# A change to a kernel

A Trainium2 kernel in raw Bass. Each change is traced through the code before it is run; then its result is given, and at the end why.

## The inputs

From the reference program:

~~~python
kernel_name = 'mk_recurrent_d1_jaxref_r4_831326'
_drawn_inputs = setup_inputs
def setup_inputs(seed: int=0):
    np.random.seed(seed)
    _w = jnp.asarray
    def _L0_attn_setup():
        import jax, jax.numpy as jnp
        import numpy as np
        from math import sqrt
        EMBED_DIM = 256
        NUM_HEADS = 16
        HEAD_DIM = EMBED_DIM // NUM_HEADS
        CAUSAL = True
        key = jax.random.key(seed)
        ks = jax.random.split(key, 5)
        B, S, E = (2, 512, EMBED_DIM)
        x = jax.random.normal(ks[0], (B, S, E), dtype=jnp.float32)
        scale = 1.0 / sqrt(E)
        Wq = jax.random.normal(ks[1], (E, E), dtype=jnp.float32) * scale
        Wk = jax.random.normal(ks[2], (E, E), dtype=jnp.float32) * scale
        Wv = jax.random.normal(ks[3], (E, E), dtype=jnp.float32) * scale
        Wo = jax.random.normal(ks[4], (E, E), dtype=jnp.float32) * scale
        return {'x': x, 'Wq': Wq, 'Wk': Wk, 'Wv': Wv, 'Wo': Wo}
    _L0_attn_in = _L0_attn_setup()
    def _L0_ffn_setup():
        import jax, jax.numpy as jnp
        import numpy as np
        DIM = 256
        HIDDEN = 768
        SCALE = 1.0 / 127.0
        def _dequant(w_int, dtype):
            return w_int.astype(dtype) * jnp.asarray(SCALE, dtype)
        key = jax.random.key(seed)
        k_x, k_g, k_u, k_d = jax.random.split(key, 4)
        x = jax.random.normal(k_x, (4, 512, DIM), dtype=jnp.float32)
        w_gate = jax.random.randint(k_g, (HIDDEN, DIM), -127, 128, dtype=jnp.int32)
        w_up = jax.random.randint(k_u, (HIDDEN, DIM), -127, 128, dtype=jnp.int32)
        w_down = jax.random.randint(k_d, (DIM, HIDDEN), -127, 128, dtype=jnp.int32)
        return {'x': x, 'w_gate': w_gate, 'w_up': w_up, 'w_down': w_down}
    _L0_ffn_in = _L0_ffn_setup()
    _d = {'L0_attn_x': _L0_attn_in['x'], 'L0_attn_Wq': _L0_attn_in['Wq'], 'L0_attn_Wk': _L0_attn_in['Wk'], 'L0_attn_Wv': _L0_attn_in['Wv'], 'L0_attn_Wo': _L0_attn_in['Wo'], 'L0_ffn_w_gate': _L0_ffn_in['w_gate'], 'L0_ffn_w_up': _L0_ffn_in['w_up'], 'L0_ffn_w_down': _L0_ffn_in['w_down']}
    _x0 = _d['L0_attn_x']
    _d['L0_attn_x'] = jax.random.normal(jax.random.fold_in(jax.random.key(seed), 1), (16, 512, 256), dtype=_x0.dtype)
    del _x0
    return _d
def setup_inputs(seed=0):
    import zlib
    import numpy as np
    out = dict(_drawn_inputs(seed))
    spreads = {}
    factors = {}
    for name, (base, spread) in spreads.items():
        noise = np.random.default_rng([zlib.crc32(name.encode()), seed]).standard_normal(out[name].shape)
        drawn = base * np.exp(spread * noise) if base else spread * noise
        out[name] = jnp.asarray(drawn.astype(out[name].dtype))
    for name, factor in factors.items():
        out[name] = (out[name] * factor).astype(out[name].dtype)
    return out
~~~

## The kernel

This version passes the check below.

~~~python
import concourse.bass as bass
from concourse import mybir
from contextlib import ExitStack
FP32, F32R, BF16, INT32 = mybir.dt.float32, mybir.dt.float32r, mybir.dt.bfloat16, mybir.dt.int32
ACT = mybir.ActivationFunctionType
ALU = mybir.AluOpType
AX = mybir.AxisListType
P = 128
B, S, E = 16, 512, 256
H = 16
D = E // H
F = 768
KT = E // P
FT = F // P
TT = S // P
PAIRS = H // 2
HALF = 2 * P
ROWS = 3 * D
MROW = ROWS
VW = D + 1
SCALE_W = 1.0 / 127.0
SCALE_S = 1.0 / D ** 0.5
EPS = 1e-5
MASKED = -3.0e38
SEG = [(0,), (1,), (2, 3)]
COUNT = dict(
    f_tr=KT, f_qk=4, f_v=2, f_gu=2 * FT, f_dn=TT, f_op=TT, f_mt=1, f_sm=44, f_st=48, f_pv=12,
    d_ln=3, d_rs=1, d_rc=2, d_xn=1, d_xh=KT, d_xl=KT, d_qh=4, d_ql=4, d_v=2, d_t=2 * FT, d_a=2 * FT, d_h=2 * FT,
    d_hh=2 * FT, d_hl=2 * FT, d_t2=TT, d_g=TT, d_y=TT, d_fin=TT, d_nmh=1, d_nml=1, d_sm=44, d_ex=48,
    d_mk=12, d_ov=4, d_on=2, d_oh=2, d_ol=2)
def maxima_banks():
    banks = []
    for first in (0, PAIRS // 2):
        for parity in (0, 1):
            for i, together in ((0, 4), (1, 2), (2, 1), (3, 1)):
                for j in range(first, first + PAIRS // 2, together):
                    banks.append((i, parity, range(j, j + together)))
    return banks
MAXIMA = maxima_banks()
def merge(a, b):
    out, ta, tb = [], sum(c for c, _ in a), sum(c for c, _ in b)
    i = j = 0
    ca = cb = 0.0
    while i < len(a) or j < len(b):
        if j >= len(b) or (i < len(a) and ca / ta <= cb / tb):
            ca += a[i][0]
            out.append(a[i])
            i += 1
        else:
            cb += b[j][0]
            out.append(b[j])
            j += 1
    return out
def attention_units():
    units = []
    for n in range(13):
        if n < 12:
            for c in range(4):
                units.append(((.22, .16, .22)[n % 3], ("st", 0, 4 * n + c)))
        if n:
            units.append(((1.0, .8, 1.0)[(n - 1) % 3], ("pv", 0, n - 1)))
        if n in (6, 7, 8, 10):
            units.append((0., ({6: "od", 7: "or", 8: "ob", 10: "on"}[n], 0, 0)))
    return units
def feed_forward_units(half, ahead):
    units = []
    for f in range(FT + 1):
        if f < FT:
            units.append((1.3, ("gu", ahead, half * FT + f)))
        if f:
            units.append((0., ("hs", ahead, half * FT + f - 1)))
    return units + [(2.0, ("dn", ahead, 2 * half + j)) for j in range(2)]
def next_batch_units():
    early = [(.5, ("tr", 1, 0)), (.5, ("tr", 1, 1)), (1.3, ("qk", 1, 0)), (1.3, ("qk", 1, 1)), (1.3, ("v", 1, 0)),
             (0., ("ls", 1, 0)), (1.3, ("qk", 1, 2)), (1.3, ("qk", 1, 3)), (1.3, ("v", 1, 1)), (0., ("ls", 1, 1)),
             (0., ("xc", 1, 0))]
    ffn = feed_forward_units(0, 1)
    maxima = [(.4, ("sm", 1, k)) for k in range(len(MAXIMA))]
    return early + ffn[:3] + merge(ffn[3:], maxima)
def schedule(last=True, current=True, following=True):
    second = feed_forward_units(1, 0)
    head = [(0., ("ld", 1, 0))] + second[:6]
    fill = [(0., ("ln", 1, 0)), (0., ("od", -1, 1))] + second[6:9] + [(0., ("or", -1, 1))] + second[9:12]
    fill += [(0., ("ob", -1, 1))] + second[12:] + [(0., ("on", -1, 1))] + next_batch_units()[:2]
    fill += [(.7, ("op", -1, j)) for j in range(TT)] + next_batch_units()[2:]
    units, n = [], 0
    for _, u in head + merge(attention_units(), fill) + [(0., ("mt", 1, 0))]:
        bank = None
        if u[0] in RELEASED:
            bank = n % 3
            n += 1
        if {-1: last, 0: current, 1: following}[u[1]]:
            units.append((*u, bank))
    return units
RELEASED = dict(tr="d_xl", qk="d_ql", v="d_v", gu="d_h", dn="d_g", op="d_y", mt="d_nml")
def build(nc, x, wqT, wkT, wvT, woT, wgT, wuT, wdT, out, scratch_qk, scratch_o, scratch_r):
    with ExitStack() as ctx:
        def sb(name, shape, dt=FP32):
            return ctx.enter_context(nc.sbuf_tensor(name, shape, dt))
        def bank(name):
            return ctx.enter_context(nc.psum_tensor(name, [P, 512], FP32))
        def sem(name):
            return ctx.enter_context(nc.semaphore(name))
        W = {w: [sb(f"w{w}_{part}", [P, k, n]) for part in ("hi", "lo")]
             for w, k, n in (("k", KT, E), ("q", KT, E), ("v", KT, E), ("g", KT, F), ("u", KT, F), ("d", FT, E), ("o", KT, E))}
        X = [sb(f"x{i}", [P, TT, E]) for i in range(2)]
        XIN = sb("x_in", [P, TT, E])
        XN = sb("xn", [P, TT, E])
        STATS = sb("stats", [P, TT, 6])
        MV = sb("mv", [P, TT, 2])
        VAR = sb("var", [P, TT])
        RSTD = sb("rstd", [P, TT])
        MINUS_HALF = sb("minus_half", [P, TT])
        XT = [sb(f"xt_{part}", [P, KT, S]) for part in ("hi", "lo")]
        QKP = [sb(f"qk_{part}", [P, 2, S]) for part in ("hi", "lo")]
        QS = [sb(f"q_stack{i}", [P, PAIRS, S]) for i in range(2)]
        KS = [sb(f"k_stack{i}", [P, PAIRS, S]) for i in range(2)]
        V = [sb(f"v{i}", [P, TT, H, VW]) for i in range(2)]
        MX = sb("row_max", [P, 64])
        NM = [sb(f"neg_max_{part}", [64, P]) for part in ("hi", "lo")]
        PR = sb("probs", [P, 2, 4, 512])
        O = sb("o", [P, 2, S])
        OC = sb("o_compact", [P, S])
        SUMS = sb("sums", [64, 64])
        RSUMS = sb("sum_reciprocals", [64, 64])
        RDEN = sb("o_reciprocals", [P, S])
        OT = [sb(f"o_{part}", [P, KT, S]) for part in ("hi", "lo")]
        T = sb("tanh", [P, 2, HALF])
        HF = sb("h", [P, 2, HALF])
        HT = [sb(f"h_{part}", [P, FT, HALF]) for part in ("hi", "lo")]
        T2 = sb("tanh_out", [P, E])
        GATES = sb("gates", [P, 2, TT, E])
        G = [GATES[:, i, :, :] for i in range(2)]
        Y = sb("y", [P, 2, E])
        IDF = sb("identity", [P, P])
        IDB = sb("identity_bf16", [P, P], BF16)
        MASK = sb("causal_mask", [P, 4, P], BF16)
        ZERO = sb("zeros", [P, 512], BF16)
        MISC = [bank(f"misc{i}") for i in range(3)]
        SMB = [bank(f"maxima{i}") for i in range(2)]
        STB = [bank(f"scores{i}") for i in range(2)]
        PVB = bank("values")
        sems = {name: sem(name) for name in COUNT}
        s_const, s_fixed, s_passed = sem("s_const"), sem("s_fixed"), sem("s_passed")
        s_w = {w: sem(f"s_w{w}") for w in W}
        c_wf, c_wh, c_wl = sem("c_wf"), sem("c_wh"), sem("c_wl")
        s_xc, s_sum, s_rst = sem("s_xc"), sem("s_sum"), sem("s_rst")
        s_x, s_out, s_m = sem("s_x"), sem("s_out"), sem("s_m")
        s_qkst = [sem(f"s_qkst{i}") for i in range(2)]
        s_stack = {w: sem(f"s_stack_{w}") for w in "kq"}
        s_ost = [sem(f"s_ost{i}") for i in range(2)]
        s_oc = [sem(f"s_oc{i}") for i in range(2)]
        def r(ap):
            return ap.bitcast(F32R)
        def nth(name, beta, k):
            return beta * COUNT[name] + k + 1
        def wait(e, s, value, apart=False):
            if isinstance(value, int) and value <= 0:
                return
            e.wait_ge(s, value)
            if (apart or e is nc.sync) and not isinstance(value, int):
                e.sem_inc(s_passed, 1)
        def after(e, name, beta, k, apart=False):
            wait(e, sems[name], nth(name, beta, k), apart)
        def signal(ins, name):
            ins.then_inc(sems[name], 1)
        def parts_product(dst, lhs, rhs, start, stop):
            todo = [(0, 0), (0, 1), (1, 0)]
            for j, (a, b) in enumerate(todo):
                last = nc.tensor.matmul(dst, r(lhs[a]), r(rhs[b]), start=start and j == 0, stop=stop and j == 2)
            return last
        def u_ld(en, e, beta, par, k, bank, prev):
            if en == "sp":
                after(e, "d_xn", beta - 1, 0)
                wait(e, s_xc, 16 * beta)
                e.dma_start(XIN[:], x[beta].rearrange("(t p) e -> p t e", p=P)).then_inc(s_x, 16)
        def u_xc(en, e, beta, par, k, bank, prev):
            if en == "sp":
                wait(e, s_out, 32 * (beta - 1))
                wait(e, s_x, 16 * (beta + 1))
                e.dma_start(X[par][:], XIN[:]).then_inc(s_xc, 16)
        def u_ln(en, e, beta, par, k, bank, prev):
            if en == "dve":
                wait(e, s_x, 16 * (beta + 1))
                for t in range(TT):
                    last = e.bn_stats(STATS[:, t, :], XIN[:, t, :])
                signal(last, "d_ln")
                after(e, "d_ln", beta, 0, apart=True)
                for t in range(TT):
                    last = e.bn_aggr(MV[:, t, :], STATS[:, t, :])
                signal(last, "d_ln")
                after(e, "d_ln", beta, 1)
                signal(e.tensor_scalar_add(VAR[:], MV[:, :, 1], EPS), "d_ln")
                after(e, "d_rs", beta, 0)
                after(e, "f_tr", beta - 1, KT - 1)
                for t in range(TT):
                    last = e.tensor_scalar(XN[:, t, :], XIN[:, t, :], MV[:, t, 0:1], RSTD[:, t:t + 1],
                                           ALU.subtract, ALU.mult)
                signal(last, "d_xn")
            elif en == "pool":
                after(e, "d_ln", beta, 2)
                signal(e.tensor_tensor(RSTD[:], VAR[:], MINUS_HALF[:], ALU.pow), "d_rs")
        def u_tr(en, e, beta, par, k, bank, prev):
            if en == "pe":
                after(e, "d_xn", beta, 0)
                prev(e)
                for t in range(TT):
                    last = e.transpose(bank[:, t * P:(t + 1) * P], XN[:, t, k * P:(k + 1) * P], IDF[:])
                signal(last, "f_tr")
            elif en == "act":
                after(e, "f_tr", beta, k)
                signal(e.activation(r(XT[0][:, k, :]), bank[:], ACT.Copy), "d_xh")
            elif en == "dve":
                after(e, "d_xh", beta, k)
                signal(e.tensor_tensor(r(XT[1][:, k, :]), bank[:], XT[0][:, k, :], ALU.subtract), "d_xl")
        def u_qk(en, e, beta, par, k, bank, prev):
            w, m = "kkqq"[k], k % 2
            if en == "pe":
                after(e, "d_xl", beta, KT - 1)
                prev(e)
                for t in range(KT):
                    last = parts_product(bank[:], [part[:, t, m * P:(m + 1) * P] for part in W[w]],
                                         [part[:, t, :] for part in XT], t == 0, t == KT - 1)
                signal(last, "f_qk")
            elif en == "act":
                after(e, "f_qk", beta, k)
                wait(e, s_qkst[m], 64 * beta + 32 * (k // 2))
                signal(e.activation(r(QKP[0][:, m, :]), bank[:], ACT.Copy), "d_qh")
            elif en == "dve":
                after(e, "d_qh", beta, k)
                signal(e.tensor_tensor(r(QKP[1][:, m, :]), bank[:], QKP[0][:, m, :], ALU.subtract), "d_ql")
            elif en == "sp":
                wait(e, s_stack[w], 96 * beta)
                after(e, "d_ql", beta, k)
                for part in range(2):
                    e.dma_start(scratch_qk[k // 2, part, m * P:(m + 1) * P, :], QKP[part][:, m, :])\
                     .then_inc(s_qkst[m], 16)
        def u_ls(en, e, beta, par, k, bank, prev):
            if en == "sp":
                for m in range(2):
                    wait(e, s_qkst[m], 64 * beta + 32 * (k + 1))
                stack, order = ((KS[par], (0, 0, 1)), (QS[par], (0, 1, 0)))[k]
                for slot, part in enumerate(order):
                    rows = scratch_qk[k, part].rearrange("(pair parity d) s -> parity d pair s", parity=2, d=D)
                    for parity in range(2):
                        at = 64 * parity + D * slot
                        e.dma_start(stack[at:at + D, :, :], rows[parity]).then_inc(s_stack["kq"[k]], 16)
        def u_v(en, e, beta, par, k, bank, prev):
            if en == "pe":
                prev(e)
                for j in range(2):
                    t = 2 * k + j
                    for kt in range(KT):
                        last = parts_product(bank[:, j * E:(j + 1) * E], [part[:, kt, t * P:(t + 1) * P] for part in XT],
                                             [part[:, kt, :] for part in W["v"]], kt == 0, kt == KT - 1)
                signal(last, "f_v")
            elif en == "act":
                after(e, "f_v", beta, k)
                for j in range(2):
                    last = e.activation(V[par][:, 2 * k + j, :, 0:D],
                                        bank[:, j * E:(j + 1) * E].rearrange("p (h d) -> p h d", d=D), ACT.Copy)
                signal(last, "d_v")
        def u_gu(en, e, beta, par, k, bank, prev):
            half, f = divmod(k, FT)
            slot = k % 2
            if en == "pe":
                prev(e)
                for j, w in enumerate("gu"):
                    for kt in range(KT):
                        last = parts_product(bank[:, j * HALF:(j + 1) * HALF],
                                             [part[:, kt, f * P:(f + 1) * P] for part in W[w]],
                                             [part[:, kt, half * HALF:(half + 1) * HALF] for part in XT],
                                             kt == 0, kt == KT - 1)
                signal(last, "f_gu")
            elif en == "act":
                after(e, "f_gu", beta, k)
                after(e, "d_h", beta, k - 2)
                signal(e.activation(T[:, slot, :], bank[:, 0:HALF], ACT.Tanh, scale=0.5 * SCALE_W), "d_t")
            elif en == "dve":
                after(e, "d_t", beta, k)
                signal(e.scalar_tensor_tensor(out=T[:, slot, :], in0=T[:, slot, :], scalar=1.0, in1=bank[:, 0:HALF],
                                              op0=ALU.add, op1=ALU.mult), "d_a")
                after(e, "d_a", beta, k)
                after(e, "d_hl", beta, k - 2)
                signal(e.scalar_tensor_tensor(out=HF[:, slot, :], in0=bank[:, HALF:2 * HALF],
                                              scalar=0.5 * SCALE_W * SCALE_W, in1=T[:, slot, :],
                                              op0=ALU.mult, op1=ALU.mult), "d_h")
        def u_hs(en, e, beta, par, k, bank, prev):
            f, slot = k % FT, k % 2
            if en == "act":
                after(e, "d_h", beta, k)
                signal(e.activation(r(HT[0][:, f, :]), HF[:, slot, :], ACT.Copy), "d_hh")
            elif en == "pool":
                after(e, "d_hh", beta, k)
                signal(e.tensor_tensor(r(HT[1][:, f, :]), HF[:, slot, :], HT[0][:, f, :], ALU.subtract), "d_hl")
        def u_dn(en, e, beta, par, k, bank, prev):
            half, j = divmod(k, 2)
            if en == "pe":
                after(e, "d_hl", beta, half * FT + FT - 1)
                prev(e)
                for f in range(FT):
                    last = parts_product(bank[:, 0:E], [part[:, f, j * P:(j + 1) * P] for part in HT],
                                         [part[:, f, :] for part in W["d"]], f == 0, f == FT - 1)
                signal(last, "f_dn")
            elif en == "act":
                after(e, "f_dn", beta, k)
                after(e, "d_g", beta, k - 1)
                signal(e.activation(T2[:], bank[:, 0:E], ACT.Tanh, scale=0.5 * SCALE_W), "d_t2")
            elif en == "dve":
                after(e, "d_t2", beta, k)
                signal(e.scalar_tensor_tensor(out=G[par][:, k, :], in0=T2[:], scalar=1.0, in1=bank[:, 0:E],
                                              op0=ALU.add, op1=ALU.mult), "d_g")
        def u_sm(en, e, beta, par, k, bank, prev):
            i, parity, pairs = MAXIMA[k]
            keys, n = P * (i + 1), len(pairs)
            low = 64 * parity
            scores = SMB[k % 2][:, 0:n * keys].rearrange("p (n t) -> p n t", n=n)
            if en == "pe":
                if k == 0:
                    for w in "kq":
                        wait(e, s_stack[w], 96 * (beta + 1))
                after(e, "d_sm", beta, k - 2)
                for j, pair in enumerate(pairs):
                    nc.tensor.matmul(scores[:, j, :], r(QS[par][low:low + ROWS, pair, i * P:(i + 1) * P]),
                                     r(KS[par][low:low + ROWS, pair, 0:keys]), start=j == 0, stop=False,
                                     skip_group_check=True)
                last = nc.tensor.matmul(scores[:, :, i * P:keys], IDB[:], MASK[:, 0:n, :], start=False, stop=True,
                                        skip_group_check=True)
                signal(last, "f_sm")
            elif en == "dve":
                after(e, "f_sm", beta, k)
                at = parity * 32 + pairs[0] * 4 + i
                signal(e.tensor_reduce(MX[:, at:at + 4 * (n - 1) + 1:4], scores, axis=AX.X, op=ALU.max), "d_sm")
        def u_mt(en, e, beta, par, k, bank, prev):
            if en == "pe":
                prev(e)
                after(e, "d_sm", beta, len(MAXIMA) - 1, apart=True)
                signal(e.transpose(bank[0:64, 0:P], MX[:], IDF[:]), "f_mt")
            elif en == "act":
                after(e, "f_mt", beta, 0)
                wait(e, s_m, 64 * beta)
                signal(e.activation(r(NM[0][:]), bank[0:64, 0:P], ACT.Copy, scale=-1.0), "d_nmh")
            elif en == "dve":
                after(e, "d_nmh", beta, 0)
                signal(e.scalar_tensor_tensor(out=r(NM[1][:]), in0=bank[0:64, 0:P], scalar=-1.0, in1=NM[0][:],
                                              op0=ALU.mult, op1=ALU.subtract), "d_nml")
            elif en == "sp":
                after(e, "d_nml", beta, 0)
                for parity in range(2):
                    for part in range(2):
                        row = 64 * parity + MROW + part
                        e.dma_start(QS[par][row:row + 1, :, :].rearrange("o a (i s) -> o (a i) s", i=TT),
                                    NM[part][32 * parity:32 * parity + 32, :]).then_inc(s_m, 16)
        def segment_offsets(seg):
            at = 0
            for j in SEG[seg]:
                yield j, at, S - j * P
                at += S - j * P
        def u_st(en, e, beta, par, k, bank, prev):
            g, rest = divmod(k, 12)
            seg, c = divmod(rest, 4)
            n = 3 * g + seg
            head = 4 * g + c
            low, pair = 64 * (head % 2), head // 2
            width = sum(w for _, _, w in segment_offsets(seg))
            if en == "pe":
                if k == 0:
                    wait(e, s_m, 64 * (beta + 1))
                after(e, "d_ex", beta, k - 2)
                for j, at, w in segment_offsets(seg):
                    last = nc.tensor.matmul(STB[k % 2][:, at:at + w], r(KS[par][low:low + ROWS + 2, pair, j * P:(j + 1) * P]),
                                            r(QS[par][low:low + ROWS + 2, pair, j * P:S]), start=True, stop=True)
                signal(last, "f_st")
            elif en == "act":
                if c == 0:
                    after(e, "f_pv", beta, n - 2)
                after(e, "f_st", beta, k)
                signal(e.activation(PR[:, n % 2, c, 0:width], STB[k % 2][:, 0:width], ACT.Exp, scale=SCALE_S), "d_ex")
            elif en == "pool" and c == 3:
                after(e, "d_ex", beta, k, apart=True)
                tiles = len(SEG[seg])
                diag = PR[:, n % 2, :, :].rearrange("p c (b s) -> p c b s", s=HALF)[:, :, 0:tiles, 0:P]
                signal(e.affine_select(out=diag, in_=diag, compare_op=ALU.is_ge, fill=0.0, base=0,
                                       pattern=[[0, 4], [0, tiles], [1, P]], channel_multiplier=-1), "d_mk")
        def u_pv(en, e, beta, par, k, bank, prev):
            g, seg = divmod(k, 3)
            if en == "pe":
                if k == 0:
                    after(e, "d_v", beta, 1)
                if seg == 0:
                    after(e, "d_ov", beta, g - 1)
                after(e, "d_mk", beta, k)
                for j, at, w in segment_offsets(seg):
                    for c in range(4):
                        last = nc.tensor.matmul(PVB[32 * c:32 * c + VW, j * P:S], V[par][:, j, 4 * g + c, :],
                                                PR[:, k % 2, c, at:at + w], start=j == 0, stop=j == TT - 1)
                signal(last, "f_pv")
            elif en == "act" and seg == 2:
                wait(e, s_ost[g % 2], 32 * beta + 16 * (g // 2))
                after(e, "f_pv", beta, k)
                signal(e.activation(O[:, g % 2, :], PVB[:], ACT.Copy), "d_ov")
            elif en == "sp" and seg == 2:
                wait(e, s_oc[g // 2], 32 * beta)
                after(e, "d_ov", beta, g)
                e.dma_start(scratch_o[g * P:(g + 1) * P, :], O[:, g % 2, :]).then_inc(s_ost[g % 2], 16)
        def heads8(k):
            return scratch_o[k * 2 * P:(k + 1) * 2 * P, :].rearrange("(h r) s -> h r s", r=32)
        def u_od(en, e, beta, par, k, bank, prev):
            if en == "sp":
                for m in range(2):
                    wait(e, s_ost[m], 32 * beta + 16 * (k + 1))
                after(e, "d_ol", beta, k - 1)
                e.dma_start(SUMS[:], heads8(k)[:, D, :].rearrange("h (a s) -> h a s", s=64)).then_inc(s_sum, 16)
                e.dma_start(OC[:], heads8(k)[:, 0:D, :]).then_inc(s_oc[k], 16)
        def u_or(en, e, beta, par, k, bank, prev):
            if en == "dve":
                wait(e, s_sum, 32 * beta + 16 * (k + 1))
                signal(e.reciprocal(RSUMS[:], SUMS[:]), "d_rc")
            elif en == "sp":
                after(e, "d_rc", beta, k)
                e.dma_start(scratch_r[k].rearrange("h (a s) -> (h a) s", s=64), RSUMS[:]).then_inc(s_rst, 16)
        def u_ob(en, e, beta, par, k, bank, prev):
            if en == "sp":
                wait(e, s_rst, 32 * beta + 16 * (k + 1))
                e.dma_start(RDEN[:], scratch_r[k].rearrange("h (o s) -> h o s", o=1).to_broadcast([8, D, S])).then_inc(s_oc[k], 16)
        def u_on(en, e, beta, par, k, bank, prev):
            if en == "pool":
                wait(e, s_oc[k], 32 * (beta + 1))
                signal(e.tensor_tensor(OC[:], OC[:], RDEN[:], ALU.mult), "d_on")
            elif en == "act":
                after(e, "d_on", beta, k)
                signal(e.activation(r(OT[0][:, k, :]), OC[:], ACT.Copy), "d_oh")
            elif en == "dve":
                after(e, "d_oh", beta, k)
                signal(e.tensor_tensor(r(OT[1][:, k, :]), OC[:], OT[0][:, k, :], ALU.subtract), "d_ol")
        def u_op(en, e, beta, par, k, bank, prev):
            if en == "pe":
                after(e, "d_ol", beta, 1)
                prev(e)
                for kt in range(KT):
                    last = parts_product(bank[:, 0:E], [part[:, kt, k * P:(k + 1) * P] for part in OT],
                                         [part[:, kt, :] for part in W["o"]], kt == 0, kt == KT - 1)
                signal(last, "f_op")
            elif en == "dve":
                after(e, "f_op", beta, k)
                after(e, "d_fin", beta, max(k - 2, -1))
                signal(e.scalar_tensor_tensor(out=Y[:, k % 2, :], in0=bank[:, 0:E], scalar=0.5 * SCALE_W, in1=G[par][:, k, :],
                                              op0=ALU.mult, op1=ALU.mult), "d_y")
            elif en == "pool":
                after(e, "d_y", beta, k)
                if k == 0:
                    wait(e, s_xc, 16 * (beta + 1))
                signal(e.tensor_tensor(X[par][:, k, :], Y[:, k % 2, :], X[par][:, k, :], ALU.add), "d_fin")
            elif en == "sp" and k % 2:
                after(e, "d_fin", beta, k)
                e.dma_start(out[beta].rearrange("(t p) e -> p t e", p=P)[:, k - 1:k + 1, :],
                            X[par][:, k - 1:k + 1, :]).then_inc(s_out, 16)
        UNIT = dict(ld=u_ld, ln=u_ln, tr=u_tr, qk=u_qk, ls=u_ls, v=u_v, gu=u_gu, hs=u_hs, dn=u_dn, sm=u_sm,
                    mt=u_mt, st=u_st, pv=u_pv, od=u_od, ob=u_ob, on=u_on, op=u_op, xc=u_xc)
        UNIT["or"] = u_or
        def step(en, e, b, parity, units, users):
            for kind, ahead, k, n in units:
                def prev(e, n=n):
                    if n in users:
                        last, last_ahead, last_k = users[n]
                        after(e, RELEASED[last], b + last_ahead, last_k)
                UNIT[kind](en, e, b + ahead, (parity + ahead) % 2, k, None if n is None else MISC[n], prev)
                if n is not None:
                    users[n] = (kind, ahead, k)
            return {n: (kind, ahead - 1, k) for n, (kind, ahead, k) in users.items()}
        def run(en, e):
            users = step(en, e, -1, 1, schedule(last=False, current=False), {})
            if en in ("act", "sp"):
                wait(e, c_wl, len(W))
            users = step(en, e, 0, 0, schedule(last=False), users)
            with e.Fori(0, (B - 2) // 2) as pair:
                b = 2 * pair + 1
                after_one = step(en, e, b, 1, schedule(), dict(users))
                step(en, e, b + 1, 0, schedule(), after_one)
            users = step(en, e, B - 1, 1, schedule(following=False), users)
            step(en, e, B, 0, schedule(current=False, following=False), users)
        stage_p = PR[:].rearrange("p a b c -> p (a b c)")
        stage_g = GATES[:].rearrange("p a t e -> p (a t e)")
        WEIGHTS = [
            ("k", wkT, stage_p[:, 0:512], 0), ("q", wqT, stage_p[:, 512:1024], 0), ("v", wvT, stage_p[:, 1024:1536], 0),
            ("g", wgT, stage_p[:, 1536:3072], 0), ("u", wuT, stage_g[:, 0:1536], 0),
            ("o", woT, stage_p[:, 3072:3584], 0), ("d", wdT, stage_p[:, 0:1536], 3)]
        print("SBUF left", nc.sbuf_bytes_remaining)
        block = ctx.enter_context(nc.Block())
        @block.gpsimd
        def _(e):
            e.memset(IDF[:], 0.0).then_inc(s_const, 1)
            e.memset(IDB[:], 0.0).then_inc(s_const, 1)
            e.memset(MASK[:], 0.0).then_inc(s_const, 1)
            e.memset(ZERO[:], 0.0).then_inc(s_const, 1)
            e.memset(MINUS_HALF[:], -0.5).then_inc(s_const, 1)
            e.wait_ge(s_const, 5)
            for m in (IDF, IDB):
                e.affine_select(out=m[:], in_=m[:], compare_op=ALU.not_equal, fill=1.0, base=0,
                                pattern=[[-1, P]], channel_multiplier=1).then_inc(s_const, 1)
            e.affine_select(out=MASK[:], in_=MASK[:], compare_op=ALU.is_ge, fill=MASKED, base=0,
                            pattern=[[0, 4], [-1, P]], channel_multiplier=1).then_inc(s_const, 1)
            for stack in KS:
                e.memset(stack[:], 1.0).then_inc(s_const, 1)
            for v in V:
                e.memset(v[:], 1.0).then_inc(s_const, 1)
            run("pool", e)
        @block.sync
        def _(e):
            for w, src, stage, free in WEIGHTS:
                wait(e, c_wl, free)
                dst = stage if src.dtype == FP32 else stage.bitcast(INT32)
                e.dma_start(dst.rearrange("p (t n) -> p t n", t=src.shape[0] // P),
                            src.rearrange("(t p) n -> p t n", p=P)).then_inc(s_w[w], 16)
            e.wait_ge(s_const, 12)
            run("sp", e)
            e.wait_ge(s_out, 32 * B)
        @block.scalar
        def _(e):
            for n, (w, src, stage, _) in enumerate(WEIGHTS):
                if src.dtype == FP32:
                    e.wait_ge(s_w[w], 16)
                else:
                    e.wait_ge(c_wf, "gud".index(w) + 1)
                e.activation(r(W[w][0][:]).rearrange("p t n -> p (t n)"), stage, ACT.Copy).then_inc(c_wh, 1)
            e.wait_ge(s_const, 12)
            run("act", e)
        @block.vector
        def _(e):
            for n, (w, src, stage, _) in enumerate(WEIGHTS):
                e.wait_ge(s_w[w], 16)
                if src.dtype != FP32:
                    e.tensor_copy(stage, stage.bitcast(INT32)).then_inc(c_wf, 1)
                e.wait_ge(c_wh, n + 1)
                e.tensor_tensor(r(W[w][1][:]).rearrange("p t n -> p (t n)"), stage,
                                W[w][0][:].rearrange("p t n -> p (t n)"), ALU.subtract).then_inc(c_wl, 1)
            run("dve", e)
        @block.tensor
        def _(e):
            e.wait_ge(s_const, 12)
            nc.tensor.matmul(PVB[:], ZERO[:, 0:P], ZERO[:], start=True, stop=True).then_inc(s_fixed, 1)
            e.wait_ge(c_wl, len(W))
            run("pe", e)
_IN = [("x", "L0_attn_x"), ("wqT", "L0_attn_Wq"), ("wkT", "L0_attn_Wk"), ("wvT", "L0_attn_Wv"), ("woT", "L0_attn_Wo"),
       ("wgT", "L0_ffn_w_gate"), ("wuT", "L0_ffn_w_up"), ("wdT", "L0_ffn_w_down")]
def kernel(**inputs):
    import numpy as np
    import concourse.bacc as bacc
    from concourse.bass_utils import run_bass_kernel_spmd
    nc = bacc.Bacc("TRN2", target_bir_lowering=False, num_devices=1, dynamic_dma_scratch_size=1024)
    arrays, args = {}, []
    for name, source in _IN:
        a = np.asarray(inputs[source])
        a = np.ascontiguousarray(a if name == "x" else a.T)
        arrays[name] = a
        args.append(nc.dram_tensor(name, a.shape, mybir.dt.from_np(a.dtype), kind="ExternalInput").ap())
    out = nc.dram_tensor("out", [B, S, E], FP32, kind="ExternalOutput").ap()
    scratch_qk = nc.dram_tensor("scratch_qk", [2, 2, E, S], FP32).ap()
    scratch_o = nc.dram_tensor("scratch_o", [H * 32, S], FP32).ap()
    scratch_r = nc.dram_tensor("scratch_r", [KT, 8, S], FP32).ap()
    build(nc, *args, out, scratch_qk, scratch_o, scratch_r)
    r = run_bass_kernel_spmd(nc, [arrays], core_ids=[0])
    return r.results[0]["out"]
~~~

## The check

Each version is built for the chip and then run in the instruction-level simulator with its race detector on. The run must end, and the outputs must be finite and agree with the reference within bounds. A version can fail by a data race, a semaphore race, a deadlock, NaN or inf, wrong values, a read of memory that it has not written, or a refusal by the build. The simulator fills memory that was never written with NaN and refuses most reads of bytes that still belong to an earlier tile. The race detector takes semaphore waits and drains, with what follows from them, as order. Queue order serves between TensorE's matmuls and transposes, except in the row-tile case below; on another engine it does not order a compute instruction's write after an earlier compute instruction's read, whatever the distance. It also counts as data races, when nothing orders them, two engines on one PSUM bank and 32-partition quadrant, reads included; two matmuls from different row tiles of one tiling mode into one bank and quadrant; and two Pool instructions in which different Q7 cores both read or both write the same 16 partitions, the cores being counted from each operand's start partition. A wait on an engine's compute instruction covers its earlier compute instructions. Most reads of SBUF or PSUM bytes last written under another tensor's name are refused, padding included.

## Change 1, to the kernel above

~~~diff
--- before.py
+++ after.py
@@ -62,29 +62,27 @@
         if n in (6, 7, 8, 10):
             units.append((0., ({6: "od", 7: "or", 8: "ob", 10: "on"}[n], 0, 0)))
     return units
-def feed_forward_units(half, ahead):
+def gated(ahead, first, last):
     units = []
-    for f in range(FT + 1):
-        if f < FT:
-            units.append((1.3, ("gu", ahead, half * FT + f)))
-        if f:
-            units.append((0., ("hs", ahead, half * FT + f - 1)))
-    return units + [(2.0, ("dn", ahead, 2 * half + j)) for j in range(2)]
-def next_batch_units():
-    early = [(.5, ("tr", 1, 0)), (.5, ("tr", 1, 1)), (1.3, ("qk", 1, 0)), (1.3, ("qk", 1, 1)), (1.3, ("v", 1, 0)),
-             (0., ("ls", 1, 0)), (1.3, ("qk", 1, 2)), (1.3, ("qk", 1, 3)), (1.3, ("v", 1, 1)), (0., ("ls", 1, 1)),
-             (0., ("xc", 1, 0))]
-    ffn = feed_forward_units(0, 1)
+    for k in range(first, last):
+        units.append((1.3, ("gu", ahead, k)))
+        if k > 0:
+            units.append((0., ("hs", ahead, k - 1)))
+    return units
+def schedule(last=True, current=True, following=True):
+    def one(kind, ahead, k, cost=0.):
+        return [(cost, (kind, ahead, k))]
+    fill = one("ld", 1, 0) + one("od", -1, 1) + gated(0, 8, 10) + one("or", -1, 1) + one("la", 1, 0)
+    fill += gated(0, 10, 11) + one("ob", -1, 1) + gated(0, 11, 12) + one("lb", 1, 0) + one("hs", 0, 11)
+    fill += one("tr", 1, 0, .5) + one("tr", 1, 1, .5) + one("on", -1, 1)
+    fill += one("qk", 1, 0, 1.3) + one("qk", 1, 1, 1.3) + one("ls", 1, 0) + one("dn", 0, 2, 2.) + one("qk", 1, 2, 1.3)
+    fill += one("qk", 1, 3, 1.3) + one("ls", 1, 1) + one("dn", 0, 3, 2.) + one("v", 1, 0, 1.3) + one("v", 1, 1, 1.3)
+    fill += [u for j in range(TT) for u in one("op", -1, j, .7)] + one("xc", 1, 0) + gated(1, 0, 2)
     maxima = [(.4, ("sm", 1, k)) for k in range(len(MAXIMA))]
-    return early + ffn[:3] + merge(ffn[3:], maxima)
-def schedule(last=True, current=True, following=True):
-    second = feed_forward_units(1, 0)
-    head = [(0., ("ld", 1, 0))] + second[:6]
-    fill = [(0., ("ln", 1, 0)), (0., ("od", -1, 1))] + second[6:9] + [(0., ("or", -1, 1))] + second[9:12]
-    fill += [(0., ("ob", -1, 1))] + second[12:] + [(0., ("on", -1, 1))] + next_batch_units()[:2]
-    fill += [(.7, ("op", -1, j)) for j in range(TT)] + next_batch_units()[2:]
+    ffn = gated(1, 2, 6) + one("hs", 1, 5) + one("dn", 1, 0, 2.) + one("dn", 1, 1, 2.)
+    fill += merge(maxima, ffn) + one("mt", 1, 0) + one("gu", 1, 6, 1.3) + gated(1, 7, 8)
     units, n = [], 0
-    for _, u in head + merge(attention_units(), fill) + [(0., ("mt", 1, 0))]:
+    for _, u in merge(attention_units(), fill):
         bank = None
         if u[0] in RELEASED:
             bank = n % 3
@@ -179,7 +177,7 @@
                 wait(e, s_out, 32 * (beta - 1))
                 wait(e, s_x, 16 * (beta + 1))
                 e.dma_start(X[par][:], XIN[:]).then_inc(s_xc, 16)
-        def u_ln(en, e, beta, par, k, bank, prev):
+        def u_la(en, e, beta, par, k, bank, prev):
             if en == "dve":
                 wait(e, s_x, 16 * (beta + 1))
                 for t in range(TT):
@@ -191,15 +189,17 @@
                 signal(last, "d_ln")
                 after(e, "d_ln", beta, 1)
                 signal(e.tensor_scalar_add(VAR[:], MV[:, :, 1], EPS), "d_ln")
+            elif en == "pool":
+                after(e, "d_ln", beta, 2)
+                signal(e.tensor_tensor(RSTD[:], VAR[:], MINUS_HALF[:], ALU.pow), "d_rs")
+        def u_lb(en, e, beta, par, k, bank, prev):
+            if en == "dve":
                 after(e, "d_rs", beta, 0)
                 after(e, "f_tr", beta - 1, KT - 1)
                 for t in range(TT):
                     last = e.tensor_scalar(XN[:, t, :], XIN[:, t, :], MV[:, t, 0:1], RSTD[:, t:t + 1],
                                            ALU.subtract, ALU.mult)
                 signal(last, "d_xn")
-            elif en == "pool":
-                after(e, "d_ln", beta, 2)
-                signal(e.tensor_tensor(RSTD[:], VAR[:], MINUS_HALF[:], ALU.pow), "d_rs")
         def u_tr(en, e, beta, par, k, bank, prev):
             if en == "pe":
                 after(e, "d_xn", beta, 0)
@@ -455,7 +455,7 @@
                 after(e, "d_fin", beta, k)
                 e.dma_start(out[beta].rearrange("(t p) e -> p t e", p=P)[:, k - 1:k + 1, :],
                             X[par][:, k - 1:k + 1, :]).then_inc(s_out, 16)
-        UNIT = dict(ld=u_ld, ln=u_ln, tr=u_tr, qk=u_qk, ls=u_ls, v=u_v, gu=u_gu, hs=u_hs, dn=u_dn, sm=u_sm,
+        UNIT = dict(ld=u_ld, la=u_la, lb=u_lb, tr=u_tr, qk=u_qk, ls=u_ls, v=u_v, gu=u_gu, hs=u_hs, dn=u_dn, sm=u_sm,
                     mt=u_mt, st=u_st, pv=u_pv, od=u_od, ob=u_ob, on=u_on, op=u_op, xc=u_xc)
         UNIT["or"] = u_or
         def step(en, e, b, parity, units, users):
@@ -485,7 +485,6 @@
             ("k", wkT, stage_p[:, 0:512], 0), ("q", wqT, stage_p[:, 512:1024], 0), ("v", wvT, stage_p[:, 1024:1536], 0),
             ("g", wgT, stage_p[:, 1536:3072], 0), ("u", wuT, stage_g[:, 0:1536], 0),
             ("o", woT, stage_p[:, 3072:3584], 0), ("d", wdT, stage_p[:, 0:1536], 3)]
-        print("SBUF left", nc.sbuf_bytes_remaining)
         block = ctx.enter_context(nc.Block())
         @block.gpsimd
         def _(e):
~~~

### Trace

1. The diff, hunk by hunk.
 - `feed_forward_units`/`next_batch_units` become `gated`; `schedule` is rewritten. It touches issue order on all engines, MISC bank rotation (`n % 3`), and, among others, the buffers XT, HT, T, HF, XIN, XN, GATES, X, QKP, OC, OT, MX, QS and KS.
 - `u_ln` is split into `u_la` (stats, VAR, pool RSTD) and `u_lb` (XN).
 - UNIT gets `la`, `lb`. The `print` is removed. No new memory, semaphore or shape.

2. Unit coverage. For batch b+1, step b gives gu 0..7: `gated(1,0,2)`, `gated(1,2,6)`, gu 6, `gated(1,7,8)`. The hs are 0 (k=1), 1..4 (k=2..5), explicit 5, then 6 (k=7). The next step gives gu 8..11 with hs 7 (k=8), 8, 9, 10, then explicit hs 11. So 12 gu and 12 hs, in order: hs 5 precedes dn 0, dn 1. dn 0,1 run in step b with ahead 1; dn 2,3 with ahead 0. COUNT matches: f_gu 12, f_dn 4, d_hl 12. Signal order within each name stays increasing, tr 0,1, qk 0..3, v 0,1, sm 0..43, op 0..3.

3. HT overwriting: HT has FT=6 slots, `f = k % FT`. hs 6 writes slot 0 (act `r(HT[0][:, f, :])`, pool `HT[1]`) while dn 0 and dn 1 read all six. The hs 6 act unit waits only `after(e, "d_h", beta, k)`. d_h 6 comes from dve after d_t 6, from act after f_gu 6. PE issues gu 6 after dn 1 (order: dn 0, dn 1, mt, gu 6). PE signals of f_gu 6 cover earlier PE instructions, so dn 1's reads are done. Closed: f_gu 6 → d_t 6 → d_h 6 → d_hh 6 → d_hl 6. The act wait is transitive. Next batch hs 0 writes slot 0 while dn 2,3 of the old batch read slots. In the new fill, dn 0,3 precedes `gated(1,0,2)` on PE, so f_gu 0 of the new batch covers dn 3. Closed.

4. XT overwriting: tr 0 of batch b+1 writes XT by act after f_tr. Readers of XT for batch b on PE: qk, v, gu 0..11. gu 11 of ahead 0 precedes tr in the fill, so f_tr covers gu 11's matmuls. d_xh follows f_tr, d_xl follows d_xh. Closed. XN: lb waits f_tr of beta−1.

5. Gate buffer: `G[par][:, k, :]`. dn 2,3 (beta b, par) write G[par][2:4]; op of beta b−1 reads G[1−par]. dn 0,1 of beta b+1 writes G[1−par][0:2] after op of b−1 has read it on dve: dve dn 0's d_g waits d_t2; the reads by op are on the same engine, earlier. Write after read on DVE needs semaphore order: op j → d_y → pool → d_fin. dve op 2 waits d_fin 0 and op 3 waits d_fin 1, covering d_y 0 and 1, whose reads are G[0], G[1]. dn 0 writes slot 0, dn 1 slot 1. Closed. Slots 2,3 of the same par are next written in step b+1 by dn 2 of beta b+1; f_gu/d_t2 chain: the MISC bank release `prev` waits `d_y` for op's bank before a later PE unit, and all later dve work hangs on PE. Closed: d_y 3 is awaited by the third RELEASED unit after it.

6. MISC rotation. RELEASED units per full step: gu 8..11 (4), tr 2, qk 4, dn 2, v 2, op 4, gu 0..7 (8), dn 2, mt 1 = 29. 29 mod 3 = 2, but n restarts at 0 each step; `users` carries the last user per bank, with ahead shifted. `Fori` uses `dict(users)` of step 0; the users at the end of any step are the last three, n=26,27,28: mt (n=26), gu 6 (27), gu 7 (28). They exist in every step with following=True, so banks 2,0,1 agree across iterations. Assigned before filtering, so banks are stable. The release test by `prev`: gu 8 takes bank 0, whose last user is gu 6 → d_h 6. gu's release d_h is the last bank reader (in1 of second op). v's release d_v: act reads only. Fine.

7. Does the first step's filter matter? Step −1 keeps only ahead 1: ld, la, lb, tr, qk, ls, v, xc, gu 0..7, hs 0..6, sm, dn 0, dn 1, mt. Fine; units with ahead 0 for beta 0 gu 8.. follow in step 0. Step B−1 drops following; step B has ahead −1 only: od 1, or, ob, on 1, op.

8. Deadlock check by engine order. u_od k=1 (ahead −1) is early; od 0, or 0, ob 0, on 0 inside attention at n=6,7,8,10. `u_od` on sp waits `s_ost[m] ≥ 32beta+32`, from pv g=2,3 in the previous step: fine. sp order: ld first waits `d_xn` beta−1 and `s_xc 16*beta`: xc of beta earlier on sp. Fine. `od` sp waits `d_ol` beta, k−1 = on 0: previous step. `or` dve waits s_sum. la dve waits s_x. lb waits d_rs from pool's la. Pool order: hs 7.. before la; pool hs 8 waits d_hh 8, from act d_h 8, dve gu 8. Order in the fill: gu 8, hs 7, gu 9, hs 8, or, la, gu 10, hs 9: each engine follows the same order, and each unit depends only on earlier units. dve `u_gu` k waits `d_hl` k−2: hs k−2 is before gu k? gu 8 needs hs 6: earlier. gu 6 needs hs 4, gu 7 needs hs 5: earlier. act `d_h` k−2 fine. dn 0 waits d_hl 5: hs 5 listed just before. dn 2 waits d_hl 11: hs 11 listed before. op needs d_ol 1 from `on`. All same linear order, so no cycle; the pool mask unit st c=3 and pv follow it too.

9. xc on sp: `wait s_out 32*(beta−1)`, needs all of op of beta−2 = ahead −1 in this step, with beta = b+1: s_out ≥ 32b means batches 0..b−1 out. op sp of ahead −1 is batch b−1, listed before xc. Closed. XIN: ld of beta+1 waits s_xc 16*(beta+1) and d_xn. op pool waits `s_xc 16*(beta+1)` for beta=b−1: X[par] of that batch loaded earlier. Good. XIN read by xc versus ld fine; la reads XIN on dve and d_xn covers it.

10. Statistics reuse: la of beta writes STATS, MV, VAR on dve. Earlier readers: MV by lb of beta−1 on dve, signalled d_xn. sp's ld waits d_xn beta−1, then s_x → dve la. Closed for MV. VAR was read by pool before d_rs beta−1, waited in lb. RSTD written by pool la: readers lb beta−1, ordered by d_xn via s_x → d_ln. lb reads MV written by dve: `after d_ln beta 1` in la precedes, on the same engine. Closed.

11. QS/KS and V: par of b+1 = 1−par. ls of b+1 writes QS[1−par], last read by attention of b−1, in the earlier step, by st. sp waits s_qkst, from d_ql, from PE qk, behind all prior st on PE. QS's row 48.. by mt of s_m: read by st only, fine. V written by act d_v after f_v on PE. Scratch_qk: qk sp waits `s_stack[w] 96*beta`. QKP: act waits s_qkst.
 A semaphore question: s_qkst[m] is incremented by 2 parts for k then for k+2. ls 0 now comes after qk 1, directly, and before qk 2. ls 0 waits 64beta+32, qk 2's DMA comes after; closed, tighter than before. For act qk 2, wait 64beta+32. Next DMA s_qkst is beyond act. Can s_qkst reach 64beta+64 before ls? No.

12. MX: sm k=0 of b+1 writes MX on dve; mt of b read MX on PE. sm's dve wait f_sm, after mt on PE; covered. NM act waits s_m 64*beta. Now mt comes before gu 6 and 7, and st k=0 of next step waits s_m. Fine. In u_mt PE `after d_sm 43`: sm in merge precedes. s_m's QS write: rows 48,49; sm reads rows 0..47 of QS, same par, done by d_sm. Different rows anyway.

13. d_sm waits and DVE T/T2: `u_dn` act writes T2 after d_g k−1; for k=0, that wait is beta*4+0 = d_g 3 of the previous batch; dn 3 earlier. Same-value semantics hold. OC: od 1 sp waits d_ol beta,0; od 0 of the next (attention n=6, ahead 0) waits d_ol b−1,1: on 1 must precede od 0 on sp only by dve. In the merged order, is on(−1,1) before od 0 (n=6)? dve and act order: `on` 1 on dve must not be placed after something waiting on od 0. The attention n=6 mark is at about half of its cost (~50%). Fill total: gu 12×1.3=15.6, tr 1, qk 5.2, dn 8, v 2.6, op 2.8, sm 17.6 = 52.8. `on` 1 is at 5.2+1 = 6.2, 12%. Far earlier. RSUMS/RDEN likewise: ob 1 at 3.9, well before ob 0. RDEN written after pool d_on through d_ol: ob 0 sp is after od 0's d_ol wait. SUMS: od 0 DMA needs reciprocal 1 done: through d_ol. OT: on 0 (n=10) writes OT[.][0], read by op of b−1: op at 5.2+1+5.2+4+2.6+2.8 = 20.8, 39% of fill, before n=10 (~77%) . The act write waits d_on → s_oc → od 0's st; order from op's PE reads: d_on comes from O written after f_pv 8 on PE, at about 69% of attention, past op. Closed.

14. OT on 1 at step b and op: on 1's slot 1 overwrite follows op of the previous batch by the same PE chain (f_pv 11). Y: `d_fin` max(k−2,−1) awaits. Y write at k=0 waits d_fin of prior batch. scratch_r: `or` 1 vs ob separate k. scratch_o: pv sp waits s_oc[g//2] ≥ 32beta; for g=0 of beta b, needs od 0, ob 0 of b−1: earlier step. For g=2 (n=9) s_oc[1] ≥ 32b needs ob 1 of b−1, at 12% of fill; listed before pv 8 on sp. Closed; s_oc waits of 32 multiples unaffected.

15. Semaphore race on s_oc[1]: `on` waits 32(beta+1); both DMAs outstanding needed. s_x, s_sum, s_rst alternate with waits before the next increments: od 0's s_sum increment follows d_ol 1. ld's s_x follows xc, which waited s_x. sp-only ordering with dve la: la waits s_x 16(b+2), next ld waits d_xn. Closed.

16. Same-engine DVE reads: T. HF slot write waits d_hl k−2. GATES staging for u at startup: stage_g read by act c_wh and dve c_wl; the first dn write in step −1 now comes on dve after c_wl wait? PE waits c_wl = 7 before run, so dve's dn follows. PR stage: act and sp wait c_wl before step 0; unaffected, since act's step −1 does not write PR.

17. Attention heads start at once in the step: st 0 now first at merge, with zero-cost ld first in ties (a wins ties: ca=cb=0, st 0 first). st k=0 PE waits s_m from mt; sp issued that in the prior step. sp for act: nothing. pv k=0 waits d_v 1 of b, prior step. PR slot in step: act waits f_pv n−2; for n=0, f_pv of beta−1. PVB g=0 waits d_ov. STB slot: d_ex. Good. The ld moving after st changes no sp wait.

18. Weighing. No fault was found. The riskiest new access is hs 6 overwriting HT slot 0 after dn 0 and dn 1; it is closed because gu 6 is issued on PE after dn 1 and f_gu 6 leads to d_h 6. A PE signal covering earlier PE work matches the Trainium skill's tensor engine page, where matmuls complete in program order. The forecast is a pass.

Verdict before the run: it passes the check (chance of passing: 85 in 100).

### Result

The version passed the check.

## Why change 1 passed

A near version deadlocked:

~~~text
DeadlockException: Deadlock detected!
simulate(): machine quiescent with 11 timeline(s) still parked — deadlock:
  Core 0: SP waits for an instruction of its own.
  The program has branches, so an instruction said to be still to come may never run.
  Core 0: SP is stuck at I-732 (EventSemaphore, just before kernel.py:179): s_out (Sem154) is 0 and must be >= 32. SP I-750 (DMACopy, kernel.py:456) would add 16, but comes 7 instructions after this wait, on the same engine; 7 more instructions would add to it.
[cut]
~~~

From that version to this one:

~~~diff
--- before.py
+++ after.py
@@ -77,6 +77,6 @@
     fill += one("tr", 1, 0, .5) + one("tr", 1, 1, .5) + one("on", -1, 1)
     fill += one("qk", 1, 0, 1.3) + one("qk", 1, 1, 1.3) + one("ls", 1, 0) + one("dn", 0, 2, 2.) + one("qk", 1, 2, 1.3)
-    fill += one("qk", 1, 3, 1.3) + one("ls", 1, 1) + one("xc", 1, 0) + one("dn", 0, 3, 2.) + one("v", 1, 0, 1.3) + one("v", 1, 1, 1.3)
-    fill += [u for j in range(TT) for u in one("op", -1, j, .7)] + gated(1, 0, 2)
+    fill += one("qk", 1, 3, 1.3) + one("ls", 1, 1) + one("dn", 0, 3, 2.) + one("v", 1, 0, 1.3) + one("v", 1, 1, 1.3)
+    fill += [u for j in range(TT) for u in one("op", -1, j, .7)] + one("xc", 1, 0) + gated(1, 0, 2)
     maxima = [(.4, ("sm", 1, k)) for k in range(len(MAXIMA))]
     ffn = gated(1, 2, 6) + one("hs", 1, 5) + one("dn", 1, 0, 2.) + one("dn", 1, 1, 2.)
~~~

The place most easily broken is `xc`'s position among the SP units. `u_xc` on `"sp"` does `wait(e, s_out, 32 * (beta - 1))` before `e.dma_start(X[par][:], XIN[:])`, because X has two buffers and the output DMAs of batch beta−2 read the same one. In step b, `("xc", 1, 0)` has beta = b+1, so the wait is 32·b. Each batch adds 32 (op 1 and op 3, 16 each). The last 32 come from `("op", -1, j)`, batch b−1, in the same step and on the same SP queue. They must therefore be issued first, and the passing fill does so: `[u for j in range(TT) for u in one("op", -1, j, .7)] + one("xc", 1, 0)`.

The near version put `one("xc", 1, 0)` after `ls` 1, ahead of every op. Steps −1 and 0 survive because the wait value is not positive. At b = 1 (beta = 2) SP needs 32, and the message reports exactly that: `s_out` is 0, must be >= 32, and SP's own I-750, a later DMACopy, would add 16. That DMA is likely op 1's store. The rule, from code and message, is that SP issues in order, so a wait cannot be met by its own later DMA.

The regrouped `hs` 6 also holds: gu 6 is issued on PE after dn 1, so f_gu 6 covers dn 1's HT reads.

On a chip. No chip run of this version is shown, and a pass in the simulator leaves that open.

The trace in hindsight. The forecast was right. Step 9 decided it: it derived s_out ≥ 32b and placed op of batch b−1 before xc, which the near run confirms.

Step 6, "in1 of second op": the bank is in0 there; in1 is T. Step 13, "(~77%)": `on` 0 follows 18.12 of 20.8, 87%. Step 13, "O written after f_pv 8": OC for k=0 needs groups 0 and 1, so f_pv 2 and 5, the latter ending near 54%. Its "about 69%" for f_pv 8 is 79%. Step 14, "ob 1 of b−1, at 12% of fill": 3.9 of 52.8 is 7%. Step 8, "xc of beta earlier on sp": `s_xc` at 16*beta needs xc only up to batch beta−1; xc of beta itself comes after ld of beta, as step 9 has it. Step 17, "with zero-cost ld first in ties": `merge` takes st 0 first on the tie, as the step's own parenthesis says. The closures survive, since op sits at 39% and ob 1 comes well before pv 8.

The pass settles the deadlock doubts of steps 8 and 9.

To carry over. When a hand-written unit order is rearranged, check for each engine's own waits that every increment counted in the value that this engine itself issues is issued earlier on that queue, evaluating the wait at the first trip where it is positive.
